# A change to a kernel

A Trainium2 kernel in raw Bass. Each change is traced through the code before it is run; then its result is given, and at the end why.

## The inputs

From the reference program:

~~~python
kernel_name = 'mk_gnn_ffn_d1_gnn_r8_70e40d'
~~~

The reference program's inputs, by name, type and shape:

~~~text
x: float32 [6250, 256]
src: int32 [206250]
dst: int32 [206250]
edge_type_8: int32 [206250]
L0_gnn_weight: float32 [8, 256, 256]
L0_gnn_h_bias: float32 [256]
L0_gnn_loop_weight: float32 [256, 256]
L0_ffn_attention_mask: float32 [8, 1, 1, 512]
L0_ffn_wr: float32 [256, 1]
L0_ffn_br: float32 [1]
L0_ffn_w1: float32 [256, 1024]
L0_ffn_b1: float32 [1024]
L0_ffn_w2: float32 [1024, 256]
L0_ffn_b2: float32 [256]
~~~

## The kernel

This version passes the check below. Parts that the changes do not touch are left out, as marked.

~~~python
import concourse.bass as bass
from concourse import mybir
from contextlib import ExitStack
P = 128
F32 = mybir.dt.float32
BF16 = mybir.dt.bfloat16
I32 = mybir.dt.int32
ALU = mybir.AluOpType
ACT = mybir.ActivationFunctionType
AX = mybir.AxisListType
def gnn_ffn_program(nc, x, src, dst, edge_type, rel_w, h_bias, loop_w, wr, br, w1, b1, w2, b2, out):
    N, D = x.shape
    E = src.shape[0]
    R = rel_w.shape[0]
    H = w1.shape[1]
    KC = D // P
    HC = H // P
    NB = -(-N // P)
    LAST = N - (NB - 1) * P
    CH = 7
    NCH = NB // CH
    J = 4
    GP = 2
    EP = 128
    GE = J * EP
    WHOLE_PAIR = J * P
    PAIRS_FULL = E // WHOLE_PAIR
    SLOTS = 4
    RD = 3
    RING = RD * SLOTS
    NG_FULL = E // GE
    ROUNDS = -(-(-(-E // GE)) // SLOTS)
    PEEL = (ROUNDS - 1) % RD + 1
    NG = ROUNDS * SLOTS
    NGT = NG + SLOTS
    CONSTS = 7
    GT = 4
    W = P // R
    KR = KC * R
    OPEN = P + W
    PIPE = 2
    STEPS = ROUNDS + NB + PIPE + 1
    FIELD = 64
    DRAIN = PIPE + 1
    SELECTED = max(1, int(0.5 * N)) - 1
    SCALE = 0.7071067811865476
    EPS = 1e-5
    FFN_STEPS = 7
    BANK = 512
    assert NB == NCH * CH and NCH % 2 == 1 and NGT <= GT * P and W * R == P and NB < FIELD
    ctx = ExitStack()
    with ctx:
        def sb(name, shape, dt=F32):
            return ctx.enter_context(nc.sbuf_tensor(name, shape, dt))
        def sem(name):
            return ctx.enter_context(nc.semaphore(name))
        table = nc.dram_tensor("normed_table", [NB * P, D], F32).ap()
        table_chunks = table.rearrange("(c v p) d -> c p v d", p=P, v=CH)
        residual = nc.dram_tensor("residual", [NB * P, D], F32).ap()
# ... lines 60 to 72 left out
        def edge_area(k):
            return flat[:, k * GT * GE:(k + 1) * GT * GE]
        src_s, type_s, dst_s = (edge_area(k).bitcast(I32).rearrange("p (t e) -> p t e", t=GT) for k in range(3))
        src_f, key_s = (edge_area(k).rearrange("p (t e) -> p t e", t=GT) for k in (3, 4))
        def row_area(k, dt=F32):
            a = flat[0:1, k * GP * BANK:(k + 1) * GP * BANK]
            return (a if dt is F32 else a.bitcast(dt)).rearrange("p (h g) -> p h g", h=GP)
        gmin_i, block_i = row_area(0, I32), row_area(1, I32)
        offset_i, parity_i = row_area(2, I32), row_area(3, I32)
        block_f, lowest, highest = row_area(4), row_area(5), row_area(10)
        goal, steps_one, steps_goal, highest_goal, entered = (
            flat[0:1, 11 * GP * BANK + k * BANK // 2:11 * GP * BANK + k * BANK // 2 + n]
            for k, n in enumerate((STEPS, STEPS, STEPS, STEPS, STEPS + 3)))
        ring_rows = messages[:, :, :].rearrange("p s (v d) -> p (s v) d", d=D)
        closed_rows = closed[:, :, :].rearrange("p k n -> p (k n)").rearrange("p (v d) -> p v d", d=D)
        chunk_rows = [ring_rows[:, c * CH:(c + 1) * CH, :] for c in range(NCH - 1)] + [closed_rows[:, 0:CH, :]]
        loop_sb = sb("loop_sb", [P, KC, D])
        normed_x = sb("normed_x", [P, D])
        normed_x_t = sb("normed_x_t", [P, KC, P])
        x_block = sb("x_block", [P, D])
        resid = sb("resid", [P, D])
        position = sb("position", [1, NG], I32)
        round_code = sb("round_code", [1, STEPS], I32)
        many_left_i = sb("many_left_i", [1, 1], I32)
        flag_i = sb("flag_i", [1, 1], I32)
        regular = sb("regular", [P, 1])
        bad = sb("bad", [P, 1])
        violations = sb("violations", [1, 1])
        normed = sb("normed", [P, D])
        normed_t = sb("normed_t", [P, KC, P])
        x1 = sb("x1", [P, D])
        stats = sb("stats", [P, 6])
# ... lines 105 to 109 left out
        one = sb("one", [P, 1])
        ident = sb("ident", [P, P])
        iota0 = sb("iota0", [P, P])
        part = sb("part", [P, 1])
# ... lines 114 to 121 left out
        def areas(of):
            at = [0]
            def take(n, dt=F32):
                a = of[:, at[0]:at[0] + n]
                at[0] += n
                return a if dt is F32 else a.bitcast(dt)
            return take
# ... lines 129 to 142 left out
        before = rt(P)
# ... lines 144 to 148 left out
        banks = [ctx.enter_context(nc.psum_tensor(f"bank{i}", [P, BANK], F32)) for i in range(8)]
# ... lines 150 to 171 left out
        loop_turned = sem("loop_turned")
        loop_t_ready = sem("loop_t_ready")
# ... lines 174 to 192 left out
        agg_taken = sem("agg_taken")
# ... lines 194 to 199 left out
        ffn_turned = sem("ffn_turned")
        ffn_norm_t = sem("ffn_norm_t")
        ffn_up = sem("ffn_up")
        ffn_gelu = sem("ffn_gelu")
        ffn_down = sem("ffn_down")
        ffn_done = sem("ffn_done")
        general_in = sem("general_in")
        general_pads = sem("general_pads")
# ... lines 208 to 212 left out
        general_message = sem("general_message")
        general_shift = sem("general_shift")
        general_onehot = sem("general_onehot")
        general_summed = sem("general_summed")
        general_added = sem("general_added")
        pick_step = sem("pick_step")
        counts_in = sem("counts_in")
        counts_out = sem("counts_out")
        output_ready = sem("output_ready")
        written = sem("written")
        def phases(eng, i):
            at = slice(i, i + 1) if isinstance(i, int) else bass.ds(i, 1)
            code = eng.value_load(round_code[0:1, at], min_val=0, max_val=8 * FIELD - 1)
            bits = [(code >> (FIELD.bit_length() - 1 + n)) & 1 for n in range(3)]
            leaving = code & (FIELD - 1)
            following = leaving + bits[2]
            entering = following + bits[1]
            return bits, [b.with_bounds(min_val=0, max_val=NB - 1) for b in (entering, following, leaving)], entering + bits[0]
        block = ctx.enter_context(nc.Block())
        @block.sync
        def _(sp):
            full_tiles = NG_FULL // P
            rest = NG_FULL - full_tiles * P
            sp.wait_ge(pads_set, 3)
            for a, to in ((dst, dst_s), (src, src_s), (edge_type, type_s)):
                sp.dma_start(to[:, 0:full_tiles, :], a[0:full_tiles * P * GE].rearrange("(t p e) -> p t e", p=P, e=GE)).then_inc(edges_in, 16)
                sp.dma_start(to[0:rest, full_tiles, :], a[full_tiles * P * GE:NG_FULL * GE].rearrange("(p e) -> p e", e=GE)).then_inc(edges_in, 16)
                sp.dma_start(to[rest:rest + 1, full_tiles, 0:E - NG_FULL * GE],
                             a[NG_FULL * GE:E].rearrange("(p e) -> p e", p=1)).then_inc(edges_in, 16)
            sp.dma_start(loop_sb[:, :, :], loop_w.rearrange("(k p) o -> p k o", p=P)).then_inc(loop_in, 16)
            def store(c):
                sp.wait_ge(norm_ready, c + 1)
                sp.dma_start(table_chunks[c], chunk_rows[c]).then_inc(stored, 16)
# ... lines 246 to 264 left out
            sp.wait_ge(stored, 16 * NCH)
            sp.dma_start(normed_x[:, :], table_blocks[0]).then_inc(normed_x_in, 16)
            sp.dma_start(x_block[:, :], x_blocks[0]).then_inc(x_block_in, 16)
            def next_block(b, rows, of):
                sp.wait_ge(loop_turned, b)
                sp.dma_start(normed_x[:, :], table_blocks[b]).then_inc(normed_x_in, 16)
                sp.wait_ge(agg_taken, b + 1)
                sp.dma_start(x_block[0:rows, :], of).then_inc(x_block_in, 16)
            def keep_residual(b):
                sp.wait_ge(resid_ready, b + 1)
                sp.dma_start(residual_blocks[b], resid[:, :]).then_inc(resid_stored, 16)
                sp.wait_ge(resid_stored, 16 * b + 16)
                sp.sem_inc(resid_free, 1)
# ... lines 278 to 283 left out
            for u in range(SLOTS):
                sp.wait_ge(pair_summed[u], ROUNDS)
            sp.wait_ge(agg_ready, NB + 1)
            for c in range(NCH):
# ... lines 288 to 296 left out
        def _(pool):
# ... lines 298 to 308 left out
            pool.dma_start(closed_rows[0:LAST, CH - 1, :], x[(NB - 1) * P:N, :]).then_inc(x_last_in, 16)
            nc.gpsimd.memset(ident[:, :], 0.0).then_inc(node_pad_set, 1)
            nc.gpsimd.memset(eps[:, :], EPS).then_inc(consts, 1)
            nc.gpsimd.memset(zero[:, :], 0.0).then_inc(consts, 1)
# ... lines 313 to 324 left out
            def gather(g):
                if g >= RING:
                    pool.wait_ge(pair_summed[g % SLOTS], (g - RING) // SLOTS + 1)
                for j in range(J):
                    pool.indirect_dma_start(messages[0:EP, g % RING, j * D:(j + 1) * D], None, table,
                                            bass.IndirectOffsetOnAxis(ap=gather_rows[0:EP, g, j:j + 1], axis=0)).then_inc(gathered[g % RING], 16)
# ... lines 331 to 337 left out
            def general_load(g, whole):
                for to, a in ((edge_src, src), (edge_type_i, edge_type), (edge_dst, dst)):
                    for first, n, parts in (((0, J, P),) if whole else ((0, (E - g * WHOLE_PAIR) // P, P),
                                                                       ((E - g * WHOLE_PAIR) // P, 1, (E - g * WHOLE_PAIR) % P))):
                        if n == 0 or parts == 0:
                            continue
                        piece = a[0:PAIRS_FULL * WHOLE_PAIR].rearrange("(g j p) -> g p j", p=P, j=J)[g] if whole else \
                            a[g * WHOLE_PAIR + first * P:g * WHOLE_PAIR + first * P + n * parts].rearrange("(j p) -> p j", p=parts)
                        pool.dma_start(to[0:parts, first:first + n], piece,
                                       allow_slow_non_contiguous=True).then_inc(general_in, 16)
            def general_gather():
                for j in range(J):
                    pool.indirect_dma_start(general_rows_sb[:, j * D:(j + 1) * D], None, table,
                                            bass.IndirectOffsetOnAxis(ap=edge_src[:, j:j + 1], axis=0),
                                            bounds_check=last_row).then_inc(general_rows, 16)
# ... lines 353 to 373 left out
        def _(act):
            for s in (ffn_norm_t, ffn_gelu, slot_cleared):
                act.sem_inc(s, 1)
            def deviate_chunk(c):
                act.wait_ge(norm_step, 2 * CH * (c + 1))
                nc.scalar.activation(chunk_deviation[:, c, :], chunk_moments[:, c, :, 1], ACT.Sqrt, bias=eps[:, 0:1]).then_inc(norm_deviation, 1)
            def norm_chunk(c):
                act.wait_ge(norm_scaled, 2 * c + 2)
                act.sem_inc(wait_carrier, 1)
                for v in range(CH):
                    last = nc.scalar.activation(chunk_rows[c][:, v, :], chunk_rows[c][:, v, :], ACT.Identity,
                                                bias=chunk_shift[:, c, v:v + 1], scale=chunk_rstd[:, c, v:v + 1])
                last.then_inc(norm_ready, 1)
            def take_tables(kind):
                for n in range(kind * GT, (kind + 1) * GT):
                    k, t = n // GT, n % GT
                    to = (gather_rows, keys)[k]
                    width = min(P, NGT - t * P)
                    act.wait_ge(slab_turned, n + 1)
                    nc.scalar.activation(to[0:EP, t * P:t * P + width, :].rearrange("p g j -> p j g"),
                                         banks[n % 2][0:EP, :].rearrange("p (j g) -> p j g", j=J)[:, :, 0:width],
                                         ACT.Copy).then_inc(slab_taken, 1)
            act.wait_ge(consts, CONSTS)
            deviate_chunk(0)
            for c in range(NCH):
# ... lines 399 to 401 left out
                if c == 1:
                    act.wait_ge(edges_in, 16 * 9)
                    nc.scalar.activation(src_f, src_s, ACT.Copy).then_inc(src_f_ready, 1)
                if c == 3:
                    take_tables(0)
            take_tables(1)
            def close(b):
                slot = (b & 1) * OPEN
                act.wait_ge(carried, b + 1)
                act.wait_ge(agg_ready, b + 1)
                act.sem_inc(wait_carrier, 1)
                nc.scalar.activation(closed[:, :, :], sums[:, :, bass.ds(slot, P)], ACT.Copy).then_inc(closed_ready, 1)
                act.wait_ge(loop_turned, b + 1)
                nc.scalar.activation(normed_x_t[:, :, :].rearrange("p k n -> p (k n)"), banks[4][:, 0:D],
                                     ACT.Copy).then_inc(loop_t_ready, 1)
                act.wait_ge(closed_ready, b + 1)
                act.sem_inc(wait_carrier, 1)
                nc.scalar.activation(sums[:, :, bass.ds(slot, OPEN)], zero[:, 0:1].unsqueeze(1).broadcast_to([P, KR, OPEN]),
                                     ACT.Copy).then_inc(slot_cleared, 1)
            def ffn_deviate_and_turn(b):
                act.wait_ge(ffn_step, FFN_STEPS * b + 3)
                nc.scalar.activation(deviation[:, :], moments[:, 1:2], ACT.Sqrt, bias=eps[:, 0:1]).then_inc(ffn_deviation, 1)
                act.wait_ge(ffn_turned, b + 2)
                act.wait_ge(ffn_up, b + 1)
                nc.scalar.activation(normed_t[:, :, :].rearrange("p k n -> p (k n)"), banks[4][:, 0:D],
                                     ACT.Copy).then_inc(ffn_norm_t, 1)
            def ffn_activate(b):
                act.wait_ge(ffn_up, b + 2)
                act.wait_ge(ffn_down, b + 1)
                for m in range(HC):
                    last = nc.scalar.activation(hidden[:, m, :], banks[5 + m // 4][:, m % 4 * P:(m % 4 + 1) * P],
                                                ACT.Gelu_apprx_tanh, bias=b1_col[:, m:m + 1])
                last.then_inc(ffn_gelu, 1)
            act.wait_ge(small_in, 16 * 5)
            act.wait_ge(tables_ready, 1)
            nc.scalar.activation(acc[:, :, :], bias_b[:, :].unsqueeze(1).broadcast_to([P, NB, D]), ACT.Copy).then_inc(acc_ready, 1)
            def finish_round(i):
                (enters, follows, _), blocks, _ = phases(act, i)
                with act.If(enters > 0):
                    close(blocks[0])
                with act.If(follows > 0):
                    ffn_deviate_and_turn(blocks[1])
                    ffn_activate(blocks[1])
            with act.Fori(1, ROUNDS) as i:
                finish_round(i)
            for n in range(DRAIN):
                finish_round(ROUNDS + n)
            many_left = act.value_load(many_left_i[0:1, 0:1], min_val=0, max_val=1)
            with act.If(many_left > 0):
                with act.Fori(ROUNDS + DRAIN, STEPS) as i:
                    finish_round(i)
        @block.tensor
        def _(pe):
            for s in (ffn_turned, ffn_up, ffn_down, agg_ready):
                pe.sem_inc(s, 1)
            pe.wait_ge(consts, CONSTS)
            def turn_tables(k):
                slab = (src_f, key_s)[k]
                pe.wait_ge((src_f_ready, keys_flat)[k], 1)
                for t in range(GT):
                    n = k * GT + t
                    if n > 1:
                        pe.wait_ge(slab_taken, n - 1)
                    for j in range(J):
                        last = nc.tensor.transpose(banks[n % 2][0:EP, j * P:(j + 1) * P], slab[:, t, j * EP:(j + 1) * EP], ident[:, :])
                    last.then_inc(slab_turned, 1)
            turn_tables(0)
            pe.wait_ge(keys_flat, 1)
            for h, bank in ((0, 4), (1, 7)):
                for t in range(GT):
                    last = nc.tensor.matmul(banks[bank][0:1, t * P:(t + 1) * P], gmin[:, t, h:h + 1],
                                            ident[:, :], start=True, stop=True)
            last.then_inc(spread, 1)
            turn_tables(1)
            pe.wait_ge(bad_ready, 1)
            pe.wait_ge(slab_taken, 2 * GT)
            nc.tensor.matmul(banks[0][:, 0:1], one_rows, bad[:, :], start=True, stop=True).then_inc(bad_total, 1)
            pe.wait_ge(tables_ready, 1)
            def general_pair(g):
                for j in range(J):
# ... lines 482 to 484 left out
                    for k in range(KC):
                        last = nc.tensor.transpose(banks[5][:, k * P:(k + 1) * P],
                                                   general_rows_sb[:, j * D + k * P:j * D + (k + 1) * P], ident[:, :])
                    last.then_inc(general_turned, 1)
                    pe.wait_ge(general_t, n + 1)
                    for q in range(4):
                        for k in range(KC):
                            last = nc.tensor.matmul(banks[q][:, :], normed_t[:, k, :], rel_sb[:, k, q * BANK:(q + 1) * BANK],
                                                    start=(k == 0), stop=(k == KC - 1))
                    last.then_inc(general_products, 1)
                pe.wait_ge(general_message, J * g + J + 1)
                pe.sem_inc(wait_carrier, 1)
                with pe.Fori(0, NB) as b:
                    n = g * NB + b
                    pe.wait_ge(general_onehot, n + 1)
                    for j in range(J):
                        last = nc.tensor.matmul(banks[4][:, 0:D], onehot[:, SLOTS - 1, j, :], general_messages[:, j * D:(j + 1) * D],
                                                start=(j == 0), stop=(j == J - 1))
                    last.then_inc(general_summed, 1)
            flag = pe.value_load(flag_i[0:1, 0:1], min_val=0, max_val=1)
            with pe.If(flag > 0):
                pe.wait_ge(rel_in, 16 * KC)
                with pe.Fori(0, PAIRS_FULL + 1) as g:
                    general_pair(g)
            def sum_pair(i, u, turn, use):
                slot = turn * SLOTS + u
                pe.wait_ge(onehot_ready[u // 2], i + 1)
                pe.wait_ge(gathered[slot], 16 * J * (use + 1))
                if not isinstance(i, int) or i > 0:
                    pe.wait_ge(sum_taken[u], 2 * i)
                for h in range(GP):
                    for k in range(KC):
                        for e in range(J // GP):
                            j = h * (J // GP) + e
                            last = nc.tensor.matmul(banks[u][:, h * D + k * P:h * D + (k + 1) * P],
                                                    messages[0:EP, slot, j * D + k * P:j * D + (k + 1) * P], onehot[0:EP, u, j, :],
                                                    start=(e == 0), stop=(e == J // GP - 1))
                last.then_inc(pair_summed[u], 1)
            def loop_turn(b):
                pe.wait_ge(normed_x_in, 16 * b + 16)
                pe.wait_ge(agg_taken, b + 1)
                for k in range(KC):
                    last = nc.tensor.transpose(banks[4][:, k * P:(k + 1) * P], normed_x[:, k * P:(k + 1) * P], ident[:, :])
                last.then_inc(loop_turned, 1)
            def relation_products(b):
                pe.wait_ge(closed_ready, b + 1)
                pe.wait_ge(loop_t_ready, b + 1)
                pe.wait_ge(ffn_norm_t, b + 1)
                for n in range(KR):
                    k, r = n // R, n % R
                    last = nc.tensor.matmul(banks[4][:, 0:D], closed[:, n, :], rel_sb[:, k, r * D:(r + 1) * D],
                                            start=(n == 0), stop=False)
                for k in range(KC):
                    last = nc.tensor.matmul(banks[4][:, 0:D], normed_x_t[:, k, :], loop_sb[:, k, :],
                                            start=False, stop=(k == KC - 1))
                last.then_inc(agg_ready, 1)
            def ffn_turn(b):
                pe.wait_ge(ffn_norm, b + 1)
                pe.wait_ge(ffn_norm_t, b + 1)
                for k in range(KC):
                    last = nc.tensor.transpose(banks[4][:, k * P:(k + 1) * P], normed[:, k * P:(k + 1) * P], ident[:, :])
                last.then_inc(ffn_turned, 1)
            def ffn_first(b):
                pe.wait_ge(ffn_norm_t, b + 2)
                pe.wait_ge(ffn_gelu, b + 1)
                for m in range(HC):
                    for k in range(KC):
                        last = nc.tensor.matmul(banks[5 + m // 4][:, m % 4 * P:(m % 4 + 1) * P],
                                                w1_sb[:, k, m * P:(m + 1) * P], normed_t[:, k, :],
                                                start=(k == 0), stop=(k == KC - 1))
                last.then_inc(ffn_up, 1)
            def ffn_second(b):
                pe.wait_ge(ffn_gelu, b + 2)
                pe.wait_ge(ffn_done, 2 * b + 1)
                for m in range(HC):
                    last = nc.tensor.matmul(banks[7][:, 0:D], hidden[:, m, :], w2_sb[:, m, :],
                                            start=(m == 0), stop=(m == HC - 1))
                last.then_inc(ffn_down, 1)
            def tensor_round(i, sum_one):
                (enters, follows, leaves), blocks, _ = phases(pe, i)
                sum_one(0)
                with pe.If(leaves > 0):
                    ffn_second(blocks[2])
                sum_one(1)
                with pe.If(enters > 0):
                    loop_turn(blocks[0])
                sum_one(2)
                with pe.If(follows > 0):
                    ffn_turn(blocks[1])
                sum_one(3)
                with pe.If(follows > 0):
                    ffn_first(blocks[1])
                with pe.If(enters > 0):
                    relation_products(blocks[0])
            for u in range(SLOTS):
                sum_pair(0, u, 0, 0)
            pe.wait_ge(rel_in, 16 * KC)
            pe.wait_ge(ffn_w_in, 32)
            pe.wait_ge(loop_in, 16)
            for i in range(1, PEEL):
                tensor_round(i, lambda u: sum_pair(i, u, i % RD, i // RD))
            with pe.Fori(0, (ROUNDS - PEEL) // RD) as m:
                for v in range(RD):
                    tensor_round(RD * m + PEEL + v, lambda u: sum_pair(RD * m + PEEL + v, u, (PEEL + v) % RD, m + (PEEL + v) // RD))
            for n in range(DRAIN):
                tensor_round(ROUNDS + n, lambda u: None)
            many_left = pe.value_load(many_left_i[0:1, 0:1], min_val=0, max_val=1)
            with pe.If(many_left > 0):
                with pe.Fori(ROUNDS + DRAIN, STEPS) as i:
                    tensor_round(i, lambda u: None)
            for r in range(8):
                pe.wait_ge(counts_in, r + 1)
                nc.tensor.matmul(banks[0][:, 0:15], one_rows, pick_counts[:, :], start=True, stop=True).then_inc(counts_out, 1)
            pe.wait_ge(counts_in, 9)
            nc.tensor.matmul(banks[0][:, 0:1], one_rows, above_count[:, :], start=True, stop=True)
            nc.tensor.matmul(banks[1][:, 0:NB], one_rows, tied[:, :], start=True, stop=True)
            nc.tensor.matmul(banks[2][:, 0:NB], before[:, :], tied[:, :], start=True, stop=True).then_inc(counts_out, 1)
        @block.vector
        def _(dve):
            V = nc.vector
            count = {}
            for s in (agg_taken, ffn_done, resid_free):
                dve.sem_inc(s, 1)
            def link(s, ins):
                count[s.name] = count.get(s.name, 0) + 1
                ins.then_inc(s, 1)
                dve.wait_ge(s, count[s.name])
            def moments_of(c):
                for v in range(CH):
                    V.bn_stats(chunk_stats[:, c, v, :], chunk_rows[c][:, v, :]).then_inc(norm_step, 1)
                dve.wait_ge(norm_step, 2 * CH * c + CH)
                dve.sem_inc(wait_carrier, 1)
                for v in range(CH):
                    V.bn_aggr(chunk_moments[:, c, v, :], chunk_stats[:, c, v, :]).then_inc(norm_step, 1)
            def factors_of(c):
                dve.wait_ge(norm_deviation, c + 1)
                V.reciprocal(chunk_rstd[:, c, :], chunk_deviation[:, c, :]).then_inc(norm_scaled, 1)
                dve.wait_ge(norm_scaled, 2 * c + 1)
                V.scalar_tensor_tensor(chunk_shift[:, c, :], chunk_moments[:, c, :, 0], -1.0, chunk_rstd[:, c, :], ALU.mult, ALU.mult).then_inc(norm_scaled, 1)
            def index(ins):
                link(index_step, ins)
            def row(ins):
                link(row_step, ins)
            def index_stage():
# ... lines 629 to 634 left out
                whole = GP * (GT - 1)
                index(V.tensor_reduce(first[:, 0:whole], dst_g[:, 0:whole, :], AX.X, ALU.min))
                index(V.tensor_reduce(first[:, whole:], key_g[:, whole:, :], AX.X, ALU.min))
                index(V.tensor_reduce(span, dst_g, AX.X, ALU.max))
                index(V.tensor_scalar_min(first, first, float(N - 1)))
                index(V.tensor_tensor(span, span, first, ALU.subtract))
                index(V.tensor_tensor(key_g, dst_g, first.unsqueeze(2).broadcast_to([P, GT * GP, GE // GP]), ALU.subtract))
                V.scalar_tensor_tensor(key_g, type_g, float(W), key_g, ALU.mult, ALU.add).then_inc(keys_flat, 1)
                index(V.tensor_scalar(span, span, float(W), None, ALU.is_ge))
                index(V.tensor_reduce(bad[:, :], span, AX.X, ALU.add))
            def window_stage():
# ... lines 646 to 651 left out
                row(V.tensor_scalar(offset_i, gmin_i, P - 1, None, ALU.bitwise_and))
                row(V.tensor_scalar(block_i, gmin_i, P.bit_length() - 1, None, ALU.logical_shift_right))
                row(V.tensor_scalar(parity_i, block_i, 1, None, ALU.bitwise_and))
                row(V.scalar_tensor_tensor(offset_i, parity_i, float(OPEN), offset_i, ALU.mult, ALU.add))
                row(V.scalar_tensor_tensor(position[:, :], offset_i[:, 1, 0:NG], 512.0, offset_i[:, 0, 0:NG], ALU.mult, ALU.add))
                row(V.tensor_copy(block_f, block_i))
            def order_stage():
                row(V.memset(goal, float(NB)))
                row(V.tensor_copy(goal[:, 0:ROUNDS], block_f[:, 0, 0:NG].rearrange("p (i u) -> p i u", u=SLOTS)[:, :, 1]))
                row(V.memset(goal[:, 0:1], 0.0))
                row(V.memset(steps_one, 1.0))
                row(V.memset(steps_goal, 0.0))
                row(V.tensor_tensor_scan(highest_goal, goal, steps_goal, 0.0, ALU.max, ALU.max))
                row(V.memset(entered[:, 0:3], 0.0))
                row(V.tensor_tensor_scan(entered[:, 3:3 + STEPS], steps_one, highest_goal, 0.0, ALU.add, ALU.min))
                e = [entered[:, n:n + STEPS] for n in range(4)]
                row(V.tensor_scalar(steps_goal, e[2], float(FIELD), None, ALU.mult))
                row(V.scalar_tensor_tensor(steps_goal, e[3], float(FIELD), steps_goal, ALU.mult, ALU.add))
                row(V.scalar_tensor_tensor(steps_goal, e[1], float(2 * FIELD), steps_goal, ALU.mult, ALU.add))
                row(V.scalar_tensor_tensor(round_code[:, :], e[0], float(1 - 4 * FIELD), steps_goal, ALU.mult, ALU.add))
                row(V.tensor_scalar(many_left_i[:, :], entered[:, 3 + ROUNDS + DRAIN - 3:3 + ROUNDS + DRAIN - 2], float(NB), None, ALU.is_lt))
                by_round = [a[:, 0, 0:NG].rearrange("p (i u) -> p i u", u=SLOTS) for a in (lowest, highest)]
                past, now = (entered[:, 2 + n:2 + n + ROUNDS].unsqueeze(2) for n in range(2))
                row(V.tensor_copy(by_round[0][:, :, 0:1], past))
                row(V.tensor_copy(by_round[0][:, :, 1:4], now.broadcast_to([1, ROUNDS, 3])))
                row(V.tensor_scalar(by_round[1][:, :, 0:2], past.broadcast_to([1, ROUNDS, 2]), 1.0, None, ALU.add))
                row(V.tensor_scalar(by_round[1][:, :, 2:4], now.broadcast_to([1, ROUNDS, 2]), 1.0, None, ALU.add))
                for h in range(GP):
                    of_groups = block_f[:, h, 0:NG]
                    row(V.tensor_tensor(lowest[:, 1, 0:NG], lowest[:, 0, 0:NG], of_groups, ALU.is_gt))
                    row(V.tensor_tensor(highest[:, 1, 0:NG], of_groups, highest[:, 0, 0:NG], ALU.is_gt))
                    row(V.tensor_tensor(lowest[:, 1, 0:NG], lowest[:, 1, 0:NG], highest[:, 1, 0:NG], ALU.add))
                    row(V.tensor_reduce(violations[:, :], lowest[:, 1, 0:NG], AX.X, ALU.add))
                    row(V.tensor_tensor(bad[0:1, :], bad[0:1, :], violations[:, :], ALU.add))
                dve.sem_inc(bad_ready, 1)
            def load_moments(c):
                if c < NCH - 1:
                    dve.wait_ge(x_in[c], 16)
                else:
                    dve.wait_ge(x_last_in, 32)
                moments_of(c)
# ... lines 693 to 702 left out
            row(V.tensor_scalar(regular[:, :], banks[0][:, 0:1], 0.0, None, ALU.is_equal))
            row(V.tensor_scalar(flag_i[:, :], regular[0:1, :], -1.0, 1.0, ALU.mult, ALU.add))
            dve.sem_inc(tables_ready, 1)
            def build(i, half):
                at = slice(SLOTS * i + 2 * half, SLOTS * i + 2 * half + 2) if isinstance(i, int) else \
                    bass.ds(SLOTS * i + 2 * half, 2)
                V.tensor_tensor(onehot[0:EP, 2 * half:2 * half + 2, :, :].rearrange("p u j c -> p (u j) c"),
                                iota0[0:EP, :].unsqueeze(1).broadcast_to([EP, 2 * J, P]),
                                keys[0:EP, at, :].rearrange("p g j -> p (g j)").unsqueeze(2).broadcast_to([EP, 2 * J, P]),
                                ALU.is_equal).then_inc(onehot_ready[half], 1)
# ... lines 713 to 716 left out
            with dve.If(flag > 0):
# ... lines 718 to 720 left out
                def general_pair(g):
# ... lines 722 to 725 left out
                    for j in range(J):
                        n = J * g + j
                        V.tensor_scalar(of_relation[:, :], iota0[:, 0:R], edge_type_f[:, j:j + 1], None, ALU.is_equal).then_inc(general_cast, 1)
                        dve.wait_ge(general_turned, n + 1)
                        V.tensor_copy(normed_t[:, :, :].rearrange("p k n -> p (k n)"), banks[5][:, 0:D]).then_inc(general_t, 1)
                        dve.wait_ge(general_products, n + 1)
                        for r in range(R):
# ... lines 733 to 743 left out
                    with dve.Fori(0, NB) as b:
# ... lines 745 to 749 left out
                        for j in range(J):
                            last = V.tensor_scalar(onehot[:, SLOTS - 1, j, :], iota0[:, :], shifted[:, j:j + 1], None, ALU.is_equal)
                        last.then_inc(general_onehot, 1)
                        dve.wait_ge(general_summed, n + 1)
                        V.scalar_tensor_tensor(acc[:, b, :], banks[4][:, 0:D], SCALE, acc[:, b, :],
                                               ALU.mult, ALU.add).then_inc(general_added, 1)
                with dve.Fori(0, PAIRS_FULL + 1) as g:
                    general_pair(g)
                dve.wait_ge(general_added, (PAIRS_FULL + 1) * NB + 1)
            def add_pair(i, u):
# ... lines 760 to 775 left out
                for h in range(GP):
                    if h:
                        dve.wait_ge(sum_taken[u], 2 * i + 1)
                    V.scalar_tensor_tensor(sums[:, :, bass.ds(to[h], W)],
                                           banks[u][:, h * D:(h + 1) * D].rearrange("p (n m) -> p n m", m=W),
                                           regular[:, 0:1], sums[:, :, bass.ds(to[h], W)],
                                           ALU.mult, ALU.add).then_inc(sum_taken[u], 1)
            def carry(b, all_added):
                slot = (b & 1) * OPEN
                for s, n in all_added:
                    dve.wait_ge(s, n)
                dve.wait_ge(slot_cleared, b + 1)
                V.tensor_tensor(sums[:, :, bass.ds(OPEN - slot, W)], sums[:, :, bass.ds(slot + P, W)],
                                sums[:, :, bass.ds(OPEN - slot, W)], ALU.add).then_inc(carried, 1)
                dve.wait_ge(carried, b + 1)
                dve.sem_inc(wait_carrier, 1)
            def step(b, n, ins):
                ins.then_inc(ffn_step, 1)
                dve.wait_ge(ffn_step, FFN_STEPS * b + n)
            def ffn_enter(b):
                dve.wait_ge(agg_ready, b + 2)
                dve.wait_ge(x_block_in, 16 * b + 16)
                V.scalar_tensor_tensor(x1[:, :], banks[4][:, 0:D], SCALE, x_block[:, :], ALU.mult, ALU.add).then_inc(agg_taken, 1)
                dve.wait_ge(agg_taken, b + 2)
                step(b, 1, V.tensor_tensor(x1[:, :], x1[:, :], acc[:, b, :], ALU.add))
                V.bn_stats(stats[:, :], x1[:, :]).then_inc(ffn_step, 1)
                dve.wait_ge(ffn_step, FFN_STEPS * b + 2)
                dve.sem_inc(wait_carrier, 1)
                step(b, 3, V.bn_aggr(moments[:, :], stats[:, :]))
                dve.wait_ge(ffn_deviation, b + 1)
                step(b, 4, V.reciprocal(rstd[:, 0:1], deviation[:, :]))
                dve.wait_ge(ffn_turned, b + 1)
                V.tensor_scalar(normed[:, :], x1[:, :], moments[:, 0:1], rstd[:, 0:1],
                                ALU.subtract, ALU.mult).then_inc(ffn_norm, 1)
                dve.wait_ge(ffn_norm, b + 1)
                dve.wait_ge(resid_free, b + 1)
                V.tensor_tensor(resid[:, :], x1[:, :], normed[:, :], ALU.add).then_inc(resid_ready, 1)
                dve.wait_ge(resid_ready, b + 1)
                dve.sem_inc(ffn_step, 1)
                V.tensor_tensor_reduce(out=x1[:, :], in0=normed[:, :], in1=wr_b[:, :], scale=1.0, scalar=0.0,
                                       op0=ALU.mult, op1=ALU.add, accum_out=w_block[:, 0:1]).then_inc(ffn_step, 1)
                dve.wait_ge(ffn_step, FFN_STEPS * b + 6)
                V.tensor_scalar(w_all[:, bass.ds(b, 1)], w_block[:, 0:1], br_b[:, 0:1], None, ALU.add).then_inc(ffn_step, 1)
            def ffn_leave(b):
                dve.wait_ge(ffn_step, FFN_STEPS * b + 7)
                dve.wait_ge(ffn_down, b + 2)
                V.tensor_tensor(acc[:, b, :], banks[7][:, 0:D], b2_b[:, :], ALU.add).then_inc(ffn_done, 1)
                dve.wait_ge(ffn_done, 2 * b + 2)
                V.tensor_scalar(acc[:, b, :], acc[:, b, :], w_all[:, bass.ds(b, 1)],
                                None, ALU.mult).then_inc(ffn_done, 1)
            def finish_round(i, add_one, all_added, wait_cleared):
                (enters, follows, leaves), blocks, entered_after = phases(dve, i)
                add_one(0)
                with dve.If(enters > 0):
                    carry(blocks[0], all_added)
                with dve.If(follows > 0):
                    ffn_enter(blocks[1])
                add_one(1)
                with dve.If(leaves > 0):
                    ffn_leave(blocks[2])
                if wait_cleared:
                    dve.wait_ge(slot_cleared, entered_after + 1)
                    dve.sem_inc(wait_carrier, 1)
                add_one(2)
                add_one(3)
            def routing_constants():
                link(pick_step, V.tensor_scalar(before[:, :], iota0[:, :], part[:, 0:1], None, ALU.is_gt))
                link(pick_step, V.memset(zeros[:, :], 0.0))
                link(pick_step, V.tensor_scalar(real[:, :], part[:, :], float(LAST), None, ALU.is_lt))
                link(pick_step, V.tensor_scalar(pad_key[:, :], real[:, :], 40000.0, -40000.0, ALU.mult, ALU.add))
                link(pick_step, V.tensor_scalar(digits[:, :], iota0[:, 0:15], 1.0, None, ALU.add))
                link(pick_step, V.memset(tie_base[:, 0:1], 0.0))
                link(pick_step, V.memset(floor_[:, :], -32768.0))
# ... lines 849 to 851 left out
            dve.wait_ge(acc_ready, 1)
            with dve.Fori(1, ROUNDS) as i:
                finish_round(i, lambda u: add_pair(i, u), ((sum_taken[0], 2 * (i + 1)),), True)
            for n in range(DRAIN):
                finish_round(ROUNDS + n, lambda u: None, ((sum_taken[SLOTS - 1], 2 * ROUNDS),), False)
                if n == 0:
                    routing_constants()
            many_left = dve.value_load(many_left_i[0:1, 0:1], min_val=0, max_val=1)
            with dve.If(many_left > 0):
                with dve.Fori(ROUNDS + DRAIN, STEPS) as i:
                    finish_round(i, lambda u: None, ((sum_taken[SLOTS - 1], 2 * ROUNDS),), False)
            dve.wait_ge(ffn_done, 2 * NB + 1)
            w_bits = w_all[:, :].bitcast(I32)
            link(pick_step, V.tensor_scalar(sign_i[:, :], w_bits, 31, 0x7FFFFFFF, ALU.arith_shift_right, ALU.bitwise_and))
# ... lines 866 to 871 left out
            def radix_round(r, keys, shift):
                link(pick_step, V.tensor_scalar(candidates[:, :], digits[:, :], float(1 << shift), floor_[:, 0:1], ALU.mult, ALU.add))
                link(pick_step, V.tensor_tensor(compared[:, :, :], keys.unsqueeze(1).broadcast_to([P, 15, NB]),
                                                candidates[:, :].unsqueeze(2).broadcast_to([P, 15, NB]), ALU.is_ge))
                V.tensor_reduce(pick_counts[:, :], compared[:, :, :], AX.X, ALU.add).then_inc(counts_in, 1)
                dve.wait_ge(counts_out, r + 1)
                link(pick_step, V.tensor_scalar(reached[:, :], banks[0][:, 0:15], float(SELECTED), None, ALU.is_ge))
                link(pick_step, V.tensor_reduce(passed[:, :], reached[:, :], AX.X, ALU.add))
                link(pick_step, V.scalar_tensor_tensor(floor_[:, :], passed[:, :], float(1 << shift), floor_[:, :], ALU.mult, ALU.add))
# ... lines 881 to 902 left out
            for b in range(NB):
# ... lines 904 to 906 left out
                V.scalar_tensor_tensor(acc[:, b, :], acc[:, b, :], keep[:, b:b + 1], chunk_rows[c][:, v, :],
                                       ALU.mult, ALU.add).then_inc(output_ready, 1)
_NAMES = ["x", "src", "dst", "edge_type_8", "L0_gnn_weight", "L0_gnn_h_bias", "L0_gnn_loop_weight",
          "L0_ffn_wr", "L0_ffn_br", "L0_ffn_w1", "L0_ffn_b1", "L0_ffn_w2", "L0_ffn_b2"]
def kernel(**inputs):
# ... lines 912 to 917 left out
    for name in _NAMES:
        a = _np.ascontiguousarray(inputs[name])
        arrays[f"in_{name}"] = a
        args.append(nc.dram_tensor(f"in_{name}", a.shape, _mybir.dt.from_np(a.dtype), kind="ExternalInput").ap())
    shape = _np.shape(inputs["x"])
    args.append(nc.dram_tensor("node_out", shape, _mybir.dt.float32, kind="ExternalOutput").ap())
# ... lines 924 to 927 left out
~~~

## The check

Each version is built for the chip and then run in the instruction-level simulator with its race detector on. The run must end, and the outputs must be finite and agree with the reference within bounds. A version can fail by a data race, a semaphore race, a deadlock, NaN or inf, wrong values, a read of memory that it has not written, or a refusal by the build. The simulator fills memory that was never written with NaN and refuses most reads of bytes that still belong to an earlier tile.

## Change 1, to the kernel above

~~~diff
--- before.py
+++ after.py
@@ -38,7 +38,7 @@
     W = P // R
     KR = KC * R
     OPEN = P + W
-    PIPE = 2
+    PIPE = 3
     STEPS = ROUNDS + NB + PIPE + 1
     FIELD = 64
     DRAIN = PIPE + 1
@@ -82,7 +82,7 @@
         block_f, lowest, highest = row_area(4), row_area(5), row_area(10)
         goal, steps_one, steps_goal, highest_goal, entered = (
             flat[0:1, 11 * GP * BANK + k * BANK // 2:11 * GP * BANK + k * BANK // 2 + n]
-            for k, n in enumerate((STEPS, STEPS, STEPS, STEPS, STEPS + 3)))
+            for k, n in enumerate((STEPS, STEPS, STEPS, STEPS, STEPS + PIPE + 1)))
         ring_rows = messages[:, :, :].rearrange("p s (v d) -> p (s v) d", d=D)
         closed_rows = closed[:, :, :].rearrange("p k n -> p (k n)").rearrange("p (v d) -> p v d", d=D)
         chunk_rows = [ring_rows[:, c * CH:(c + 1) * CH, :] for c in range(NCH - 1)] + [closed_rows[:, 0:CH, :]]
@@ -222,12 +222,13 @@
         written = sem("written")
         def phases(eng, i):
             at = slice(i, i + 1) if isinstance(i, int) else bass.ds(i, 1)
-            code = eng.value_load(round_code[0:1, at], min_val=0, max_val=8 * FIELD - 1)
-            bits = [(code >> (FIELD.bit_length() - 1 + n)) & 1 for n in range(3)]
+            code = eng.value_load(round_code[0:1, at], min_val=0, max_val=16 * FIELD - 1)
+            bits = [(code >> (FIELD.bit_length() - 1 + n)) & 1 for n in range(PIPE + 1)]
             leaving = code & (FIELD - 1)
-            following = leaving + bits[2]
+            rising = leaving + bits[3]
+            following = rising + bits[2]
             entering = following + bits[1]
-            return bits, [b.with_bounds(min_val=0, max_val=NB - 1) for b in (entering, following, leaving)], entering + bits[0]
+            return bits, [b.with_bounds(min_val=0, max_val=NB - 1) for b in (entering, following, rising, leaving)], entering + bits[0]
         block = ctx.enter_context(nc.Block())
         @block.sync
         def _(sp):
@@ -411,19 +412,19 @@
                 act.wait_ge(agg_ready, b + 1)
                 act.sem_inc(wait_carrier, 1)
                 nc.scalar.activation(closed[:, :, :], sums[:, :, bass.ds(slot, P)], ACT.Copy).then_inc(closed_ready, 1)
-                act.wait_ge(loop_turned, b + 1)
-                nc.scalar.activation(normed_x_t[:, :, :].rearrange("p k n -> p (k n)"), banks[4][:, 0:D],
-                                     ACT.Copy).then_inc(loop_t_ready, 1)
                 act.wait_ge(closed_ready, b + 1)
                 act.sem_inc(wait_carrier, 1)
                 nc.scalar.activation(sums[:, :, bass.ds(slot, OPEN)], zero[:, 0:1].unsqueeze(1).broadcast_to([P, KR, OPEN]),
                                      ACT.Copy).then_inc(slot_cleared, 1)
+                act.wait_ge(loop_turned, b + 1)
+                nc.scalar.activation(normed_x_t[:, :, :].rearrange("p k n -> p (k n)"), banks[4][:, D:2 * D],
+                                     ACT.Copy).then_inc(loop_t_ready, 1)
             def ffn_deviate_and_turn(b):
                 act.wait_ge(ffn_step, FFN_STEPS * b + 3)
                 nc.scalar.activation(deviation[:, :], moments[:, 1:2], ACT.Sqrt, bias=eps[:, 0:1]).then_inc(ffn_deviation, 1)
                 act.wait_ge(ffn_turned, b + 2)
                 act.wait_ge(ffn_up, b + 1)
-                nc.scalar.activation(normed_t[:, :, :].rearrange("p k n -> p (k n)"), banks[4][:, 0:D],
+                nc.scalar.activation(normed_t[:, :, :].rearrange("p k n -> p (k n)"), banks[7][:, D:2 * D],
                                      ACT.Copy).then_inc(ffn_norm_t, 1)
             def ffn_activate(b):
                 act.wait_ge(ffn_up, b + 2)
@@ -436,12 +437,13 @@
             act.wait_ge(tables_ready, 1)
             nc.scalar.activation(acc[:, :, :], bias_b[:, :].unsqueeze(1).broadcast_to([P, NB, D]), ACT.Copy).then_inc(acc_ready, 1)
             def finish_round(i):
-                (enters, follows, _), blocks, _ = phases(act, i)
+                (enters, follows, rises, _), blocks, _ = phases(act, i)
                 with act.If(enters > 0):
                     close(blocks[0])
+                with act.If(rises > 0):
+                    ffn_activate(blocks[2])
                 with act.If(follows > 0):
                     ffn_deviate_and_turn(blocks[1])
-                    ffn_activate(blocks[1])
             with act.Fori(1, ROUNDS) as i:
                 finish_round(i)
             for n in range(DRAIN):
@@ -522,14 +524,14 @@
                 last.then_inc(pair_summed[u], 1)
             def loop_turn(b):
                 pe.wait_ge(normed_x_in, 16 * b + 16)
-                pe.wait_ge(agg_taken, b + 1)
+                pe.wait_ge(loop_t_ready, b)
                 for k in range(KC):
-                    last = nc.tensor.transpose(banks[4][:, k * P:(k + 1) * P], normed_x[:, k * P:(k + 1) * P], ident[:, :])
+                    last = nc.tensor.transpose(banks[4][:, D + k * P:D + (k + 1) * P], normed_x[:, k * P:(k + 1) * P], ident[:, :])
                 last.then_inc(loop_turned, 1)
             def relation_products(b):
                 pe.wait_ge(closed_ready, b + 1)
                 pe.wait_ge(loop_t_ready, b + 1)
-                pe.wait_ge(ffn_norm_t, b + 1)
+                pe.wait_ge(agg_taken, b + 1)
                 for n in range(KR):
                     k, r = n // R, n % R
                     last = nc.tensor.matmul(banks[4][:, 0:D], closed[:, n, :], rel_sb[:, k, r * D:(r + 1) * D],
@@ -542,7 +544,7 @@
                 pe.wait_ge(ffn_norm, b + 1)
                 pe.wait_ge(ffn_norm_t, b + 1)
                 for k in range(KC):
-                    last = nc.tensor.transpose(banks[4][:, k * P:(k + 1) * P], normed[:, k * P:(k + 1) * P], ident[:, :])
+                    last = nc.tensor.transpose(banks[7][:, D + k * P:D + (k + 1) * P], normed[:, k * P:(k + 1) * P], ident[:, :])
                 last.then_inc(ffn_turned, 1)
             def ffn_first(b):
                 pe.wait_ge(ffn_norm_t, b + 2)
@@ -561,21 +563,21 @@
                                             start=(m == 0), stop=(m == HC - 1))
                 last.then_inc(ffn_down, 1)
             def tensor_round(i, sum_one):
-                (enters, follows, leaves), blocks, _ = phases(pe, i)
+                (enters, follows, rises, leaves), blocks, _ = phases(pe, i)
                 sum_one(0)
                 with pe.If(leaves > 0):
-                    ffn_second(blocks[2])
+                    ffn_second(blocks[3])
                 sum_one(1)
+                with pe.If(rises > 0):
+                    ffn_first(blocks[2])
+                sum_one(2)
                 with pe.If(enters > 0):
                     loop_turn(blocks[0])
-                sum_one(2)
+                sum_one(3)
+                with pe.If(enters > 0):
+                    relation_products(blocks[0])
                 with pe.If(follows > 0):
                     ffn_turn(blocks[1])
-                sum_one(3)
-                with pe.If(follows > 0):
-                    ffn_first(blocks[1])
-                with pe.If(enters > 0):
-                    relation_products(blocks[0])
             for u in range(SLOTS):
                 sum_pair(0, u, 0, 0)
             pe.wait_ge(rel_in, 16 * KC)
@@ -662,16 +664,17 @@
                 row(V.memset(steps_one, 1.0))
                 row(V.memset(steps_goal, 0.0))
                 row(V.tensor_tensor_scan(highest_goal, goal, steps_goal, 0.0, ALU.max, ALU.max))
-                row(V.memset(entered[:, 0:3], 0.0))
-                row(V.tensor_tensor_scan(entered[:, 3:3 + STEPS], steps_one, highest_goal, 0.0, ALU.add, ALU.min))
-                e = [entered[:, n:n + STEPS] for n in range(4)]
-                row(V.tensor_scalar(steps_goal, e[2], float(FIELD), None, ALU.mult))
-                row(V.scalar_tensor_tensor(steps_goal, e[3], float(FIELD), steps_goal, ALU.mult, ALU.add))
-                row(V.scalar_tensor_tensor(steps_goal, e[1], float(2 * FIELD), steps_goal, ALU.mult, ALU.add))
-                row(V.scalar_tensor_tensor(round_code[:, :], e[0], float(1 - 4 * FIELD), steps_goal, ALU.mult, ALU.add))
-                row(V.tensor_scalar(many_left_i[:, :], entered[:, 3 + ROUNDS + DRAIN - 3:3 + ROUNDS + DRAIN - 2], float(NB), None, ALU.is_lt))
+                row(V.memset(entered[:, 0:PIPE + 1], 0.0))
+                row(V.tensor_tensor_scan(entered[:, PIPE + 1:PIPE + 1 + STEPS], steps_one, highest_goal, 0.0, ALU.add, ALU.min))
+                e = [entered[:, n:n + STEPS] for n in range(PIPE + 2)]
+                row(V.tensor_scalar(steps_goal, e[3], float(FIELD), None, ALU.mult))
+                row(V.scalar_tensor_tensor(steps_goal, e[4], float(FIELD), steps_goal, ALU.mult, ALU.add))
+                row(V.scalar_tensor_tensor(steps_goal, e[2], float(2 * FIELD), steps_goal, ALU.mult, ALU.add))
+                row(V.scalar_tensor_tensor(steps_goal, e[1], float(4 * FIELD), steps_goal, ALU.mult, ALU.add))
+                row(V.scalar_tensor_tensor(round_code[:, :], e[0], float(1 - 8 * FIELD), steps_goal, ALU.mult, ALU.add))
+                row(V.tensor_scalar(many_left_i[:, :], entered[:, PIPE + 1 + ROUNDS:PIPE + 2 + ROUNDS], float(NB), None, ALU.is_lt))
                 by_round = [a[:, 0, 0:NG].rearrange("p (i u) -> p i u", u=SLOTS) for a in (lowest, highest)]
-                past, now = (entered[:, 2 + n:2 + n + ROUNDS].unsqueeze(2) for n in range(2))
+                past, now = (entered[:, PIPE + n:PIPE + n + ROUNDS].unsqueeze(2) for n in range(2))
                 row(V.tensor_copy(by_round[0][:, :, 0:1], past))
                 row(V.tensor_copy(by_round[0][:, :, 1:4], now.broadcast_to([1, ROUNDS, 3])))
                 row(V.tensor_scalar(by_round[1][:, :, 0:2], past.broadcast_to([1, ROUNDS, 2]), 1.0, None, ALU.add))
@@ -824,7 +827,7 @@
                 V.tensor_scalar(acc[:, b, :], acc[:, b, :], w_all[:, bass.ds(b, 1)],
                                 None, ALU.mult).then_inc(ffn_done, 1)
             def finish_round(i, add_one, all_added, wait_cleared):
-                (enters, follows, leaves), blocks, entered_after = phases(dve, i)
+                (enters, follows, _, leaves), blocks, entered_after = phases(dve, i)
                 add_one(0)
                 with dve.If(enters > 0):
                     carry(blocks[0], all_added)
@@ -832,7 +835,7 @@
                     ffn_enter(blocks[1])
                 add_one(1)
                 with dve.If(leaves > 0):
-                    ffn_leave(blocks[2])
+                    ffn_leave(blocks[3])
                 if wait_cleared:
                     dve.wait_ge(slot_cleared, entered_after + 1)
                     dve.sem_inc(wait_carrier, 1)
~~~

### Trace

1. Hunks in order.
- `PIPE` 2→3: `STEPS` and `DRAIN` (now 4) grow by one.
- `entered` is `STEPS + 4` long.
- `phases`: four bits, new stage `rising`, four block numbers.
- `close`: the `normed_x_t` copy moves behind the clear of `sums` and reads `banks[4][:, D:2*D]`.
- `ffn_deviate_and_turn` reads `banks[7][:, D:2*D]`.
- ACT round order: close, activate (rises), deviate (follows).
- `loop_turn` writes `banks[4][:, D:]` and waits on `loop_t_ready >= b` instead of `agg_taken`.
- `relation_products` waits on `agg_taken` instead of `ffn_norm_t`.
- `ffn_turn` writes `banks[7][:, D:]`.
- PE round order: second, first, loop_turn, relation, ffn_turn.
- `order_stage`: new code weights, `many_left_i` index, `past`/`now` index.
- DVE `finish_round`: `leaves` uses `blocks[3]`.

2. Shapes. `sum_pair` puts `GP * D` columns into a 512-column bank, and `general_pair` covers `R*D` as 4 × 512 with R = 8, so D = 256. `D:2*D` is columns 256 to 511 and lies inside the bank. Each `row_area` piece has room `BANK // 2` = 256, and `entered` is the last piece. Its growth of two elements cannot be compared with the extent of `flat`, which is left out.

3. Round code. The sum is 64·e4 + 64·e3 + 128·e2 + 256·e1 + (1−512)·e0. This equals e0 + 64(e4−e3) + 128(e3−e2) + 256(e2−e1) + 512(e1−e0): e3 gets 128−64 = 64, e2 gets 256−128 = 128, e1 gets 512−256 = 256. Bits 6 to 9 are enters, follows, rises and leaves. The maximum is below 1024 = `16 * FIELD`. leaving = e0, rising = e1, following = e2, entering = e3. `past` at offset `PIPE` = 3 is e3 and `now` is e4, the same meaning as before. `many_left_i` reads the scan at step `ROUNDS`, as the old index `3 + ROUNDS` did. If all NB blocks have entered by step `ROUNDS`, the last block leaves at `ROUNDS + 3`, which the four drain rounds cover. The decoding is consistent.

4. Deadlock. Take a round with entering = b+1, following = b, rising = b−1, leaving = b−2.
- `ffn_second(b−2)` needs `ffn_gelu >= b`, from activate(b−2) in the previous round.
- `ffn_first(b−1)` needs `ffn_norm_t >= b+1`, from deviate(b−1) in the previous round.
- `relation_products(b+1)` needs `agg_taken >= b+2`, from the first instruction of `ffn_enter(b)`. That needs `agg_ready >= b+2` from the previous round and `carry`, which needs only `add_one(0)` and `slot_cleared`.
- It also needs `loop_t_ready` from close(b+1), which needs `carried` and `loop_turned`, both reached earlier.
- `ffn_enter(b)` later waits for `ffn_deviation`, which ACT gives after close(b+1) and activate(b−1). Those need `loop_turned` and `ffn_up`, which PE issues before relation.
- `loop_turn(b+1)` follows `sum_one(2)`, whose `sum_taken[2]` wait refers to the previous round.

No cycle appears in the printed waits. The `add_pair` waits are left out.

5. Bank 4, columns 256 to 511, write after read. `loop_turn(b+1)` waits for `loop_t_ready >= b+1`, the ACT copy of block b, so those bytes are free. For b = 0 the wait is `>= 0`. The earlier contents of bank 4 (the `gmin` rows) are behind `pe.wait_ge(tables_ready, 1)`. `normed_x_t` is overwritten in close(b+1) after `act.wait_ge(agg_ready, b + 1)` with argument b+1, that is value b+2, which means relation(b) has finished reading it.

6. Bank 4 as a bank. Can PE write columns 256 to 511 while VectorE reads columns 0 to 255? `ffn_enter(b)` runs `V.scalar_tensor_tensor(x1, banks[4][:, 0:D], ...).then_inc(agg_taken, 1)`, which takes `agg_taken` to b+2. The old `loop_turn(b+1)` waited for exactly that value with `pe.wait_ge(agg_taken, b + 1)`, and that line is gone.

Among the remaining waits before the transposes are:
- `normed_x_in`. SP issues that DMA after `loop_turned >= b+1`, before its own `agg_taken` wait for this block. Its previous `agg_taken` wait covers `ffn_enter(b−1)` only.
- `loop_t_ready >= b+1`, from the previous round.
- `sum_taken[1]` and `sum_taken[2]` at `2*i`, from the adds of round i−1.
- `onehot_ready[1] >= i+1`. The calls to `build` are not among the printed lines.
- `ffn_done >= 2(b−2)+1`, from leave(b−3).

None of these passes through `ffn_enter(b)` of round i. In the other direction, the VectorE read waits on `agg_ready`, `x_block_in` and `carried`, and behind `add_one(0)` and the other waits of `carry`; none of these covers `loop_turn(b+1)`. So the PE transposes and the VectorE read are unordered on one bank and on all 128 partitions. The Trainium skill, page "PSUM — Partial Sum Buffer", states that two engines on one bank × quadrant collide even at disjoint columns, and that the guard must be by bank, not by address.

First occurrence: the first round with entering = 1 and following = 0, that is `loop_turn(1)` against `ffn_enter(0)`. Blocks that enter with a gap between them avoid it. Where block b is still in its follow round when b+1 enters, the pair is live.

7. The same bank, two readers. close(b+1) reads `banks[4][:, D:2*D]` on ScalarE after `loop_turned`, which by step 6 no longer implies `agg_taken >= b+2`. `carried` comes before `ffn_enter` in DVE order, so it says nothing about that read. The same page counts a ScalarE read against a VectorE read in one bank as a collision too. This is a second unordered pair in the same rounds.

8. Bank 7. `ffn_turn(b)` writes columns 256 to 511, and `ffn_leave(b−2)` reads columns 0 to 255 on VectorE after `ffn_down >= b`. In DVE order `ffn_enter(b)` comes first and increments `ffn_norm`, which releases `ffn_turn(b)`. `ffn_leave(b−2)` follows after `add_one(1)`. `ffn_turn` waits on `ffn_norm` and `ffn_norm_t` only, with nothing on `ffn_done`. The transposes and the ScalarE copy in deviate(b) can therefore overlap the VectorE read of bank 7. In addition, `ffn_second(b−1)` in the next round writes columns 0 to 255 after `ffn_gelu >= b+1`, which ACT raises before deviate(b) reads columns 256 to 511. These pairs need blocks two apart or adjacent in flight, so they do not come earlier than step 6.

9. Accumulation bits. The transposes in bank 4 come before `start=(n == 0)` of relation in PE order, and matmuls complete in program order. In bank 7, `ffn_second` opens with `start=(m == 0)` and no transpose falls inside the group. `start` clears bits, not data, so the transposed half survives. No wrong sum arises from this.

10. SBUF. `normed_t` is written in deviate(b) after `ffn_up >= b+1`, meaning first(b−1) is done. `normed` is guarded by `ffn_turned >= b+1`. `hidden` is guarded by `ffn_down >= b+1`. `moments` is rewritten in enter(b+1) after enter(b) has waited on `ffn_deviation`. These byte-level orders all hold.

11. Weighing. Indices, counts and byte-level dependencies are consistent, and no deadlock is found. The faults are at bank level. First is the PE write into bank 4 against the VectorE read in `ffn_enter` (step 6), then the ScalarE read of the same bank (step 7), then bank 7 (step 8). They depend on blocks entering in close rounds and on the check tracking banks rather than bytes. If the check tracks only bytes, the version would pass. The forecast is a PSUM bank conflict, met first at `loop_turn`.

Verdict before the run: it fails with a data race (chance of passing: 36 in 100).

### Result

The version failed with a data race.

~~~text
PsumBankConflict: PSUM bank conflict (core 0): DVE READ(bank7) and the earlier PE WRITE(bank7) both use PSUM bank 7, partitions 0-31, and nothing orders them: the earlier instruction is PE instruction #301 and engine DVE is only synchronized with PE instructions through #283.
Prior Instruction I-6975 :  PE Matmult out=[dt.float32@bank7_set+384:[[512, 128], [1, 128]]] in=[dt.float32@ident_set:[[128, 128], [1, 128]], dt.float32@normed_set+128:[[256, 128], [1, 128]]] start_tensor_calc=True stop_tensor_calc=True is_transpose=True tile_size=(128, 128) tile_position=(0, 0)  update:S[ffn_turned]++1
Current Instruction I-9069 : DVE TensorTensor out=[dt.float32@acc_set:R[DVE_tmp_9074][[12544, 128], [1, 256]]] in=[dt.float32@bank7_set:[[512, 128], [1, 256]], dt.float32@b2_b_set:[[256, 128], [1, 256]]] op=AluOpType.add  update:S[ffn_done]++1
~~~

## Trying a fix

Step 8 found this: I-6975, PE #301, is the last transpose of `ffn_turn`, and I-9069 is the first add of `ffn_leave`. DVE knows PE only through #283. The patch mends that step's `ffn_second` pair too, and bank 4 of steps 6 and 7.

~~~diff
--- before.py
+++ after.py
@@ -526,4 +526,5 @@
                 pe.wait_ge(normed_x_in, 16 * b + 16)
                 pe.wait_ge(loop_t_ready, b)
+                pe.wait_ge(agg_taken, b + 1)
                 for k in range(KC):
                     last = nc.tensor.transpose(banks[4][:, D + k * P:D + (k + 1) * P], normed_x[:, k * P:(k + 1) * P], ident[:, :])
@@ -541,5 +542,6 @@
                                             start=False, stop=(k == KC - 1))
                 last.then_inc(agg_ready, 1)
-            def ffn_turn(b):
+            def ffn_turn(b, left):
+                pe.wait_ge(ffn_done, 2 * left)
                 pe.wait_ge(ffn_norm, b + 1)
                 pe.wait_ge(ffn_norm_t, b + 1)
@@ -566,9 +568,9 @@
                 (enters, follows, rises, leaves), blocks, _ = phases(pe, i)
                 sum_one(0)
+                with pe.If(rises > 0):
+                    ffn_first(blocks[2])
+                sum_one(1)
                 with pe.If(leaves > 0):
                     ffn_second(blocks[3])
-                sum_one(1)
-                with pe.If(rises > 0):
-                    ffn_first(blocks[2])
                 sum_one(2)
                 with pe.If(enters > 0):
@@ -578,5 +580,5 @@
                     relation_products(blocks[0])
                 with pe.If(follows > 0):
-                    ffn_turn(blocks[1])
+                    ffn_turn(blocks[1], blocks[2])
             for u in range(SLOTS):
                 sum_pair(0, u, 0, 0)
~~~

`rising` counts the blocks left including this round, so `2 * left` covers the last bank 7 read. `ffn_first` before `ffn_second` puts the ScalarE copy ahead of the next bank 7 write. `agg_taken` orders bank 4. The new risk is deadlock, but `ffn_leave` needs nothing from this round's `ffn_turn`, and `ffn_enter` takes bank 4 before waiting on ACT. The left-out `add_pair` and SP lines keep some doubt. Chance of passing: 85 in 100.

The patched version passed the check.

The run confirms that all the bank orders together hold in the simulator; the version was not run on a chip, and no hunk is proven alone. The patch cures the fault. It gives up the overlap of `loop_turn` with the bank 4 read, restoring one dropped wait, and that of `ffn_turn` with the `ffn_leave` read. Instead of the swap, `ffn_second` could wait on `ffn_norm_t` for the last turned block; that form was not run.

## Why change 1 failed

The rule, from the message and the Trainium skill, page "PSUM — Partial Sum Buffer": two engines on one bank × quadrant must be ordered even at different addresses. By that page a chip raises a collision error and may read wrong data if they overlap (not run). Before the change `ffn_turn` wrote bank 4, so during the rounds bank 7 held only `ffn_second` and `ffn_leave`, ordered by `ffn_down` and `ffn_done`.

The trace in hindsight. Step 11's "met first at `loop_turn`" is false: the check stopped in bank 7, at the pair that step 8 had named. Step 8's "they do not come earlier than step 6" is false too. Step 6's pair needs blocks entering in consecutive rounds; step 8's can come from entries two rounds apart, likely `ffn_leave(b−1)` with `ffn_turn(b)` here. Step 6's "First occurrence", `loop_turn(1)` against `ffn_enter(0)`, did not arise as a conflict: sharing a round, both would have run before the reported pair, and the check did not stop there. For later blocks no run shows the pairs of steps 6 and 7 as conflicts, since the patched version orders them, and step 6 rested in part on left-out lines (the `build` calls, the SP loop). The result settles step 11's doubt: between two engines the check tracks PSUM by bank × quadrant, not by byte. The strides in the message also bear out D = 256. Step 2's "Each `row_area` piece has room `BANK // 2`" is false, though nothing rests on it: a `row_area` spans `GP * BANK` = 1024 elements, and the pieces that start 256 apart are the slices of `flat` from `goal` to `entered`.

To carry over. When a change packs a second user into free columns of a PSUM bank, list every pair of accesses by different engines to the same 32-partition quadrant of that bank and find what orders each, for every spacing at which pipeline stages can share a round, not only the fully packed one.
